# A change to a kernel

A Trainium2 kernel in Tile for eight cores. Each change is traced through the code before it is run; then its result is given, and at the end why.

## The inputs

From the reference program:

~~~python
kernel_name = 'mk_adj_preln_d1_adj_r2_3ef6f4'
~~~

The reference program's inputs, by name, type and shape, before any split over the cores:

~~~text
x: bfloat16 [2048, 512]
adj: bfloat16 [2048, 2048]
L0_gnn_W1: bfloat16 [512, 64]
L0_gnn_W2: bfloat16 [64, 64]
L0_gnn_W3: bfloat16 [512, 64]
L0_gnn_U1_0: bfloat16 [512, 512]
L0_gnn_U1_1: bfloat16 [512, 512]
L0_gnn_U2_0: bfloat16 [512, 512]
L0_gnn_U2_1: bfloat16 [512, 512]
L0_gnn_gamma: bfloat16 [512]
L0_gnn_beta: bfloat16 [512]
~~~

## The kernel

This version passes the check below.

~~~python
import math
from concourse import mybir
from concourse.libnrt import PhysicalAddress, get_dma_mask_from_physical, logical_to_physical_core_id
from concourse.masks import make_identity
F32 = mybir.dt.float32
BF16 = mybir.dt.bfloat16
ALU = mybir.AluOpType
ACTF = mybir.ActivationFunctionType
AX = mybir.AxisListType
N = 2048
D = 512
DA = 64
EPS = 1e-5
NIT = 10
NE = 7
ND = 1408
NC = 1536
FLOOR = 0.0999 / N
KW = 130
CUT = 320
GROUPS = [list(range(8))]
def input_shard_spec():
    rows = (("core_a", "core_b", "hbm"), None)
    return {"x": rows, "adj": rows}
def kernel(tc, ins, outs):
    nc = tc.nc
    x, adj, out = ins["x"], ins["adj"], outs[0]
    V, S, G, T = nc.vector, nc.scalar, nc.gpsimd, nc.tensor
    SYNC = mybir.DependencyInfo(mybir.DependencyClass.Sync, mybir.DependencyReason.DATA)
    E = mybir.EngineType
    with (
        tc.sbuf_pool(name="const", bufs=1) as cp,
        tc.sbuf_pool(name="work", bufs=2) as wp,
        tc.sbuf_pool(name="tiny", bufs=4) as tp,
        tc.psum_pool(name="psL", bufs=3) as psL,
        tc.psum_pool(name="psT", bufs=2) as psT,
        tc.manual_schedule(engines={E.PE, E.DVE, E.Activation, E.Pool}),
    ):
        def acc_tile(shape):
            return psL.tile(shape, F32, name="pl")
        def tr_tile(shape, dt=BF16):
            return psT.tile(shape, dt, name="pt")
        S.preload_act_table_set("natural_log_exp_and_others")
        warm_src = cp.tile([128, 512], BF16, name="warm_src")
        V.memset(warm_src[:], 0.0)
        x_sb = cp.tile([128, 2, D], BF16, name="x_sb")
        for t in range(2):
            nc.sync.dma_start(out=x_sb[:, t, :], in_=x[t * 128 : (t + 1) * 128, :])
        W1 = cp.tile([128, 4, DA], BF16, name="W1")
        WKQ = cp.tile([128, 4, 2 * DA], BF16, name="WKQ")
        W2 = cp.tile([DA, DA], BF16, name="W2")
        nc.sync.dma_start(out=WKQ[:, :, :DA], in_=ins["L0_gnn_W3"][:, :].rearrange("(k p) m -> p k m", p=128))
        nc.sync.dma_start(out=W1[:], in_=ins["L0_gnn_W1"][:, :].rearrange("(k p) m -> p k m", p=128))
        nc.sync.dma_start(out=W2[:], in_=ins["L0_gnn_W2"][:, :])
        gam = cp.tile([128, D], BF16, name="gam")
        bet = cp.tile([128, D], BF16, name="bet")
        ident = cp.tile([128, 128], BF16, name="ident")
        make_identity(nc, ident[:])
        eps_t = cp.tile([128, 1], F32, name="eps_t")
        G.memset(eps_t[:], EPS)
        ones = cp.tile([128, 128], BF16, name="ones")
        G.memset(ones[:], 1.0)
        oF = [[cp.tile([128, m, D], BF16, name="oF%d%d" % (t, m)) for m in (3, 4)] for t in range(2)]
        for o in oF[0] + oF[1]:
            G.memset(o[:], 0.0)
        def warm(src, count, wid=512):
            if count < 1:
                return
            pt = acc_tile([128, 512])
            for _ in range(count):
                T.matmul(pt[:, :wid], lhsT=src[:, :128], rhs=src[:, :wid], start=True, stop=True)
        def copy(eng, dst, src):
            if eng == "v":
                V.tensor_copy(out=dst, in_=src)
            else:
                S.activation(out=dst, in_=src, func=ACTF.Copy)
        def gather(dst, src, pat):
            with tc.collective(replica_groups=GROUPS, shared_outs=[dst], sems=1) as cc:
                (recv,) = cc.sems
                inc = cc.remote_dma_broadcast_einops(dst, src, remote_sem=recv, repeat=pat)
                cc.wait_inc(recv, inc, acquire=[dst])
        def rstd_of(mv, tag):
            rstd = wp.tile([128, 1], F32, name="rstd_" + tag)
            S.activation(out=rstd[:], in_=mv[:, 1:2], func=ACTF.Ln, bias=eps_t[:], scale=1.0)
            S.activation(out=rstd[:], in_=rstd[:], func=ACTF.Exp, scale=-0.5)
            return rstd
        warm(warm_src, 9)
        h = cp.tile([128, 2, D], BF16, name="h")
        hT = cp.tile([128, 4, 256], BF16, name="hT")
        w1t = cp.tile([DA, 4, 128], BF16, name="w1t")
        def bn(src, tag):
            st = wp.tile([128, 6], F32, name="st_" + tag)
            V.bn_stats(out=st[:], in_=src)
            return st
        def aggr(st, tag):
            mv = wp.tile([128, 2], F32, name="mv_" + tag)
            V.bn_aggr(out=mv[:], in_=st[:])
            return mv
        mv0 = aggr(bn(x_sb[:, 0, :], "a"), "a")
        mv1 = aggr(bn(x_sb[:, 1, :], "a"), "a")
        rstd0 = rstd_of(mv0, "a")
        rstd1 = rstd_of(mv1, "a")
        hn = wp.tile([128, D], BF16, name="hn")
        V.tensor_scalar(out=hn[:], in0=x_sb[:, 0, :], scalar1=mv0[:, 0:1], scalar2=rstd0[:], op0=ALU.subtract, op1=ALU.mult)
        nmr = wp.tile([128, 1], F32, name="nmr")
        V.tensor_scalar(out=nmr[:], in0=mv1[:, 0:1], scalar1=rstd1[:], scalar2=-1.0, op0=ALU.mult, op1=ALU.mult)
        V.tensor_scalar(out=h[:, 0, :], in0=hn[:], scalar1=0.0, scalar2=None, op0=ALU.max)
        S.activation(out=h[:, 1, :], in_=x_sb[:, 1, :], func=ACTF.Relu, scale=rstd1[:], bias=nmr[:])
        pw = tr_tile([DA, 4, 128])
        for k in range(4):
            T.transpose(pw[:, k, :], W1[:, k, :], ident[:])
        copy("v", w1t[:], pw[:])
        def transp(src2, dst, t):
            pt = tr_tile([128, 4, 128])
            for k in range(4):
                T.transpose(pt[:, k, :], src2[:, t, k * 128 : (k + 1) * 128], ident[:])
            return lambda eng: copy(eng, dst[:, :, t * 128 : (t + 1) * 128], pt[:])
        def proj(lo, eng):
            dst = cp.tile([DA, 256], BF16, name="pj%d" % lo)
            pk = acc_tile([DA, 256])
            for k in range(4):
                T.matmul(pk[:], lhsT=WKQ[:, k, lo : lo + DA], rhs=hT[:, k, :], start=(k == 0), stop=(k == 3))
            copy(eng, dst[:], pk[:])
            return dst
        adjT = cp.tile([128, 16, 256], BF16, name="adjT")
        warm(warm_src, 1)
        transp(h, hT, 0)("v")
        pw2 = acc_tile([128, 4, DA])
        for k in range(4):
            T.matmul(pw2[:, k, :], lhsT=w1t[:, k, :], rhs=W2[:], start=True, stop=True)
        copy("v", WKQ[:, :, DA:], pw2[:])
        transp(h, hT, 1)("s")
        kt = cp.tile([DA, 2, 128], BF16, name="kt")
        KT0 = [cp.tile([DA, 8, 128], BF16, name="KT0%d" % t) for t in range(2)]
        def key(t):
            pk = acc_tile([DA, 128])
            for k in range(4):
                T.matmul(pk[:], lhsT=WKQ[:, k, :DA], rhs=hT[:, k, t * 128 : (t + 1) * 128], start=(k == 0), stop=(k == 3))
            copy("v", kt[:, t, :], pk[:])
        hF = cp.tile([128, 16, D], BF16, name="hF")
        kqF = cp.tile([128, 16, KW], BF16, name="kqF")
        shared = [KT0[0][:], KT0[1][:], hF[:], kqF[:]]
        first_cc = tc.collective(replica_groups=GROUPS, shared_outs=shared, sems=4)
        cc = first_cc.__enter__()
        def share(i, src, pat):
            inc = cc.remote_dma_broadcast_einops(shared[i], src, remote_sem=cc.sems[i], repeat=pat)
            cc.wait_inc(cc.sems[i], inc, acquire=[shared[i]])
        key(0)
        share(0, kt[:, 0, :], "R p f -> S p R f")
        key(1)
        share(1, kt[:, 1, :], "R p f -> S p R f")
        share(2, h[:], "R p t d -> S p (R t) d")
        qt = proj(DA, "v")
        kq = cp.tile([128, 2, KW], BF16, name="kq")
        G.memset(kq[:], 1.0)
        lnf = cp.tile([128, 1], F32, name="lnf")
        G.memset(lnf[:, 0:1], 0.5 * math.log(FLOOR))
        tab = cp.tile([128, 2, NIT + 1], F32, name="tab")
        for n in range(NIT):
            G.memset(tab[:, 0, n : n + 1], 0.5 ** (n + 1))
            G.memset(tab[:, 1, n : n + 1], -(0.5 ** (n + 1)))
        G.memset(tab[:, 0, NIT : NIT + 1], 0.5 ** NIT)
        G.memset(tab[:, 1, NIT : NIT + 1], 0.0)
        def rows_kq(t, e):
            pk = tr_tile([128, 128], F32)
            for k in range(4):
                T.matmul(pk[:], lhsT=hT[:, k, t * 128 : (t + 1) * 128], rhs=WKQ[:, k, :], start=(k == 0), stop=(k == 3))
            copy(e, kq[:, t, :128], pk[:])
        def half_logits(qt, t, rhs):
            pl = acc_tile([128, 1024])
            for b in range(2):
                T.matmul(pl[:, b * 512 : (b + 1) * 512], lhsT=qt[:, t * 128 : (t + 1) * 128], rhs=rhs(b), start=True, stop=True)
            return pl
        class Row:
            def __init__(self, key):
                self.lead = key[1] == "0"
                self.P = cp.tile([128, N], BF16, name="P" + key[1])
                self.mx = wp.tile([128, 2], F32, name="mx")
                self.f = wp.tile([128, 1], F32, name="f")
                self.nm = [None, None]
                self.ss = wp.tile([128, 2], F32, name="ss")
                self.stot = wp.tile([128, 1], F32, name="stot")
                self.w = wp.tile([128, 1], F32, name="w")
                self.fac = wp.tile([128, 2, NIT + 1], F32, name="fac")
                self.df = wp.tile([128, NIT + 1], F32, name="df")
                self.th = wp.tile([128, 1], F32, name="th")
                self.lim = wp.tile([128, 1], F32, name="lim")
                self.half = [None, None]
            def max(self, c):
                r = V.reduce_max(out=self.mx[:, c : c + 1], in_=self.half[c][:], axis=AX.X)
                self.nm[c] = wp.tile([128, 1], F32, name="nm%d" % c)
                return V.tensor_scalar(out=self.nm[c][:], in0=self.mx[:, c : c + 1], scalar1=self.mx[:, 0:1], scalar2=-1.0, op0=ALU.max, op1=ALU.mult)
            def exp(self, c):
                S.activation(out=self.P[:, c * 1024 : (c + 1) * 1024], in_=self.half[c][:], func=ACTF.Exp,
                             bias=self.nm[c][:], scale=1.0, accum_out=self.ss[:, c : c + 1])
            def factor(self):
                S.activation(out=self.f[:], in_=self.mx[:, 0:1], func=ACTF.Exp, bias=self.nm[1][:], scale=1.0)
            def rescale(self):
                V.tensor_scalar(out=self.P[:, :1024], in0=self.P[:, :1024], scalar1=self.f[:], scalar2=None, op0=ALU.mult)
            def start(self):
                S.activation(out=self.w[:], in_=self.ss[:, 0:1], func=ACTF.Ln, scale=self.f[:], bias=self.ss[:, 1:2])
                S.activation(out=self.th[:], in_=self.w[:], func=ACTF.Exp, scale=0.5, bias=lnf[:, 0:1])
            def factors(self):
                S.activation(out=self.fac[:], in_=tab[:], func=ACTF.Exp, scale=self.w[:])
                G.tensor_tensor(out=self.df[:], in0=self.fac[:, 1, :], in1=self.fac[:, 0, :], op=ALU.subtract)
            def limits(self):
                G.tensor_scalar(out=self.w[:], in0=self.w[:], scalar1=math.log(FLOOR), scalar2=None, op0=ALU.add)
                G.tensor_scalar(out=self.stot[:], in0=self.ss[:, 0:1], scalar1=self.f[:], scalar2=self.ss[:, 1:2], op0=ALU.mult, op1=ALU.add)
                G.tensor_scalar(out=self.lim[:], in0=self.stot[:], scalar1=0.1, scalar2=None, op0=ALU.mult)
            def act(self, nd=ND, slack=True):
                self.nd = nd
                self.rl = tp.tile([128, 1], F32, name="rl")
                self.sg = tp.tile([128, 1], F32, name="sg")
                ja = wp.tile([128, N - 1280], BF16, name="ja")
                jb = wp.tile([128, N - 1280], BF16, name="jb")
                S.activation(out=jb[:, : N - nd], in_=self.P[:, nd:], func=ACTF.Sign, bias=self.th[:], scale=-1.0, accum_out=self.sg[:])
                S.activation(out=ja[:, : N - nd], in_=self.P[:, nd:], func=ACTF.Relu, bias=self.th[:], scale=-1.0, accum_out=self.rl[:])
                if not slack:
                    return
                u = tp.tile([128, 1], F32, name="u")
                G.tensor_scalar(out=u[:], in0=self.sg[:], scalar1=float(N - nd), scalar2=self.th[:], op0=ALU.add, op1=ALU.mult)
                self.u2 = tp.tile([128, 1], F32, name="u2")
                G.tensor_scalar(out=self.u2[:], in0=u[:], scalar1=-0.5, scalar2=self.lim[:], op0=ALU.mult, op1=ALU.add)
            def dve(self, cols):
                jv = wp.tile([128, N], BF16, name="jv")
                self.dr = tp.tile([128, 1], F32, name="dr")
                V.scalar_tensor_tensor(out=jv[:, :cols], in0=self.P[:, :cols], scalar=self.th[:], in1=self.P[:, :cols],
                                       op0=ALU.is_lt, op1=ALU.mult, accum_out=self.dr[:])
            def act_count(self, keep=False):
                self.sg = tp.tile([128, 1], F32, name="sg")
                self.room = tp.tile([128, 1], F32, name="room")
                self.jb = jb = cp.tile([128, 512], BF16, name="jw%d" % keep) if keep else wp.tile([128, N - 1280], BF16, name="jb")
                S.activation(out=jb[:, : N - NC], in_=self.P[:, NC:], func=ACTF.Sign, bias=self.th[:], scale=-1.0, accum_out=self.sg[:])
            def act_room(self):
                S.activation(out=self.room[:], in_=self.sg[:], func=ACTF.Identity, bias=self.goal[:], scale=-0.5)
            def dve_sum(self, op, dst):
                jv = wp.tile([128, N], BF16, name="jv")
                V.tensor_scalar(out=jv[:, :NC], in0=self.P[:, :NC], scalar1=self.th[:], scalar2=None, op0=op, op1=ALU.add, accum_out=dst[:])
            def turn(self, n):
                col = lambda name: tp.tile([128, 1], F32, name=name)
                c1, g, m1, t1, room, s, rt = (col(name) for name in ("c1", "g", "m1", "t1", "room", "s", "rt"))
                self.dve_sum(ALU.is_lt, c1)
                self.act(NC, False)
                S.activation(out=g[:], in_=self.sg[:], func=ACTF.Identity, scale=0.5, bias=c1[:])
                self.dve_sum(ALU.min, m1)
                yield
                G.tensor_scalar(out=t1[:], in0=g[:], scalar1=0.5 * (N - NC) - NC, scalar2=self.th[:], op0=ALU.add, op1=ALU.mult)
                G.tensor_scalar(out=room[:], in0=self.rl[:], scalar1=t1[:], scalar2=self.lim[:], op0=ALU.subtract, op1=ALU.add)
                self.dr = m1
                self.upd(n, room)
                self.goal = col("goal")
                yield
                V.tensor_tensor(out=s[:], in0=room[:], in1=m1[:], op=ALU.subtract)
                V.reciprocal(out=rt[:], in_=self.th[:])
                yield
                S.activation(out=self.goal[:], in_=s[:], func=ACTF.Identity, scale=rt[:], bias=g[:])
            def count(self):
                self.dr = tp.tile([128, 1], F32, name="dr")
                self.dve_sum(ALU.is_lt, self.dr)
            def slack(self):
                u3 = tp.tile([128, 1], F32, name="u3")
                G.tensor_tensor(out=u3[:], in0=self.u2[:], in1=self.rl[:], op=ALU.add)
                return u3
            def upd(self, n, room, eng=G):
                q = tp.tile([128, 1], F32, name="q")
                eng.tensor_scalar(out=q[:], in0=self.dr[:], scalar1=room[:], scalar2=self.df[:, n + 1 : n + 2], op0=ALU.is_le, op1=ALU.mult)
                eng.tensor_scalar(out=self.th[:], in0=q[:], scalar1=self.fac[:, 0, n + 1 : n + 2], scalar2=self.th[:], op0=ALU.add, op1=ALU.mult)
        class Filler:
            def __init__(self, gen):
                self.gen, self.pend, self.cols = gen(self), [], ND
            def later(self, d, fn, cols=ND):
                p = [d, fn, cols]
                self.pend.append(p)
                return p
            def done(self, p):
                while any(p is o for o in self.pend):
                    yield 1
            def slot(self, hold=False):
                for p in self.pend:
                    p[0] = max(p[0] - 1, hold)
                due = [p for p in self.pend if p[0] <= 0]
                self.pend = [p for p in self.pend if p[0] > 0]
                self.cols = max([p[2] for p in due], key=lambda c: abs(c - ND), default=ND)
                for p in due:
                    p[1]()
                if self.gen is not None and next(self.gen, 0) == 0:
                    self.gen = None
            def flush(self):
                while self.gen is not None or self.pend:
                    self.slot()
        def step(r, n, fill=None, hot=False, acted=False):
            nd = fill.cols if fill is not None else ND
            if n < NE - 1:
                if not acted:
                    r.act(nd)
                r.dve(nd)
                r.upd(n, r.slack())
            elif n < NE:
                r.rest = r.turn(n)
                next(r.rest)
                next(r.rest)
            else:
                r.act_count(hot)
                if n == NE:
                    next(r.rest)
                    next(r.rest, None)
                r.count()
                r.act_room()
                if not r.lead or n < NIT - 1:
                    r.upd(n, r.room)
            if fill is not None:
                fill.slot(n == NE - 1)
                if hot:
                    warm(r.jb, hot)
        def search(rows, fill, level):
            a, b = rows
            fill.cols = ND
            step(b, 0, fill, acted=True)
            for n in range(1, NIT):
                step(a, n, fill, 7 if n == NIT - 2 else 0)
                if n == NIT - 1:
                    level(True)
                step(b, n, fill)
            fill.flush()
        def mm(po, AT, t, X, at, js, first=0, last=15, cols=slice(None)):
            for j in js:
                T.matmul(po, lhsT=AT[:, j, t * 128 : (t + 1) * 128], rhs=X[:, at(j), cols], start=(j == first), stop=(j == last))
        def halves(ca, cb, heat, first, own, ahead, mid=(lambda: None,) * 3):
            ca.compare(0)
            ca.compare(1)
            ca.product(0)
            ca.compare(2)
            cb.level()
            ca.product(1)
            ahead(heat[0])
            ca.compare(3)
            ca.product(2)
            ca.product(3)
            ahead(heat[1])
            cb.spread()
            own()
            cb.compare(0)
            cb.compare(1)
            ca.sum(4)
            cb.product(0)
            first()
            ahead(heat[2])
            cb.compare(2)
            cb.product(1)
            ahead(heat[3])
            cb.compare(3)
            mid[0]()
            cb.product(2)
            mid[1]()
            cb.product(3)
            mid[2]()
            cb.sum(4)
        class Cut:
            def __init__(self, r, AT, t, po, X, sums=None):
                self.ms, self.due, self.cols = {}, [], slice(None)
                self.r, self.AT, self.t, self.po, self.X, self.sums = r, AT, t, po, X, sums
            def level(self, decide=False):
                r = self.r
                self.pt = pt = tr_tile([128, 128], F32)
                dg = [wp.tile([128, 128], BF16, name="dg%d" % i) for i in range(1 + decide)]
                if decide:
                    step = wp.tile([128, 128], BF16, name="step")
                    for d, f in ((step, r.df), (dg[0], r.fac[:, 0, :])):
                        V.tensor_scalar(out=d[:], in0=ident[:], scalar1=r.th[:], scalar2=f[:, NIT : NIT + 1], op0=ALU.mult, op1=ALU.mult)
                    V.scalar_tensor_tensor(out=dg[1][:], in0=r.dr[:].to_broadcast([128, 128]), scalar=r.room[:], in1=step[:], op0=ALU.is_le, op1=ALU.mult)
                else:
                    S.activation(out=dg[0][:], in_=ident[:], func=ACTF.Copy, scale=r.th[:])
                for i, d in enumerate(dg):
                    T.matmul(pt[:], lhsT=ones[:], rhs=d[:], start=(i == 0), stop=(i == decide))
                if decide:
                    warm(warm_src, 3)
            def spread(self, eng="s"):
                self.thb = wp.tile([128, 128], BF16, name="thb")
                copy(eng, self.thb[:], self.pt[:])
            def part(self, c):
                return self.AT[:, c * 4 : c * 4 + 4, self.t * 128 : (self.t + 1) * 128]
            def compare(self, c):
                self.ms[c] = wp.tile([128, 4, 128], BF16, name="m")
                V.tensor_tensor(out=self.ms[c][:], in0=self.part(c), in1=self.thb[:].unsqueeze(1).to_broadcast([128, 4, 128]), op=ALU.is_ge)
            def product(self, c):
                V.tensor_tensor(out=self.part(c), in0=self.ms[c][:], in1=self.part(c), op=ALU.mult)
                self.mul(c)
            def mul(self, c):
                mm(self.po, self.AT, self.t, self.X, at1, range(4 * c, 4 * c + 4), cols=self.cols)
                if self.sums is not None:
                    two = tp.tile([128, 2, 128], BF16, name="two%d" % self.t)
                    G.tensor_tensor(out=two[:], in0=self.part(c)[:, 0:2], in1=self.part(c)[:, 2:4], op=ALU.add)
                    self.due = self.due + [(two, c)]
            def sum(self, n):
                for two, c in self.due[:n]:
                    for i in range(2):
                        T.matmul(self.sums, lhsT=two[:, i], rhs=ones[:, 0:1], start=(c == 0 and i == 0), stop=(c == 3 and i == 1))
                self.due = self.due[n:]
        at0 = lambda j: j
        at1 = lambda j: (j % 8) * 2 + j // 8
        def prep(r, early=False):
            a, b = r
            if not early:
                b.exp(0)
            a.factor()
            a.exp(1)
            last = b.max(1)
            a.rescale()
            if not early:
                b.factor()
                b.rescale()
            a.start()
            a.dve(N)
            if early:
                b.factor()
                b.exp(0)
                b.rescale()
            b.exp(1)
            b.start()
            a.limits()
            a.factors()
            a.upd(0, a.lim)
            b.limits()
            b.act(ND)
            b.factors()
            return last
        ra, rb = Row("00"), Row("01")
        k0 = lambda t: (lambda b: KT0[t][:, 4 * b : 4 * b + 4, :])
        ra.half[0] = half_logits(qt, 0, k0(0))
        ra.half[1] = half_logits(qt, 0, k0(1))
        rb.half[0] = half_logits(qt, 1, k0(0))
        ra.max(0)
        ra.exp(0)
        rows_kq(0, "s")
        rows_kq(1, "s")
        share(3, kq[:], "R p t d -> S p (R t) d")
        first_cc.__exit__(None, None, None)
        ra.max(1)
        rb.max(0)
        rb.half[1] = half_logits(qt, 1, k0(1))
        prep((ra, rb), True)
        for t in range(2):
            turned = nc.sync.dma_start_transpose(out=adjT[:, :, t * 128 : (t + 1) * 128], in_=adj[t * 128 : (t + 1) * 128, :])
        U = {}
        late = []
        for nm in ("U1_1", "U2_1", "U1_0", "U2_0"):
            U[nm] = cp.tile([128, 4, D], BF16, name=nm)
            late.append(nc.sync.dma_start(out=U[nm][:], in_=ins["L0_gnn_" + nm][:, :].rearrange("(k p) m -> p k m", p=128)))
        late.append(nc.sync.dma_start(out=gam[:], in_=ins["L0_gnn_gamma"][:].unsqueeze(0).to_broadcast([128, D])))
        late.append(nc.sync.dma_start(out=bet[:], in_=ins["L0_gnn_beta"][:].unsqueeze(0).to_broadcast([128, D])))
        for i in late:
            tc.add_manual_dep(i.ins, turned.ins.name, SYNC, reason="the neighbours' columns first")
        rs = cp.tile([128, 2], F32, name="rs")
        rsum = cp.tile([128, 2], F32, name="rsum")
        Xf1 = cp.tile([128, 2, D], BF16, name="Xf1")
        Xf1T = cp.tile([128, 4, 256], BF16, name="Xf1T")
        wv = cp.tile([128, 2, D], BF16, name="wv")
        wF = cp.tile([128, 16, D], BF16, name="wF")
        def scaled(dst, po, sc):
            return lambda: S.activation(out=dst, in_=po[:], func=ACTF.Copy, scale=sc)
        def proj_mm(po, XT, t, Wt, first=True, last=True):
            for k in range(4):
                T.matmul(po[:], lhsT=XT[:, k, t * 128 : (t + 1) * 128], rhs=Wt[:, k, :], start=(first and k == 0), stop=(last and k == 3))
        def fill0(f):
            warm(rb.P, 8)
            pr = acc_tile([128, 2])
            for t in range(2):
                for j in range(16):
                    T.matmul(pr[:, t : t + 1], lhsT=adjT[:, j, t * 128 : (t + 1) * 128], rhs=ones[:, 0:1], start=(j == 0), stop=(j == 15))
            def norm():
                V.tensor_scalar(out=rsum[:], in0=pr[:], scalar1=1.0, scalar2=1e-12, op0=ALU.add, op1=ALU.max)
                V.reciprocal(out=rs[:], in_=rsum[:])
            f.later(2, norm)
            yield 1
            po, got, turned = {}, {}, {}
            def rows(t):
                po[t] = acc_tile([128, D])
                T.matmul(po[t][:], lhsT=ident[:], rhs=h[:, t, :], start=True, stop=False)
                for j in range(0, 16, 8):
                    mm(po[t][:], adjT, t, hF, at0, range(j, j + 8), first=-1)
                    if j:
                        got[t] = f.later(2, lambda: copy("s", Xf1[:, t, :], po[t][:]), 1536)
                    yield 1
            def turn(t):
                yield from f.done(got[t])
                e = transp(Xf1, Xf1T, t)
                turned[t] = f.later(2, lambda: e("v"), 1344)
            def out(t):
                yield from f.done(turned[t])
                po = acc_tile([128, D])
                proj_mm(po, Xf1T, t, U["U1_1"])
                turned[t] = f.later(1, scaled(wv[:, t, :], po, rs[:, t : t + 1]), 1568)
            yield from rows(0)
            yield from rows(1)
            yield from turn(0)
            yield 1
            yield from turn(1)
            yield from out(0)
            yield 1
            yield from out(1)
            yield from f.done(turned[1])
            gather(wF[:], wv[:], "R p t d -> S p (R t) d")
        AT0 = cp.tile([128, 16, 256], BF16, name="AT")
        nc.sync.dma_start_transpose(out=AT0[:, :, 0:128], in_=ra.P[:])
        nc.sync.dma_start_transpose(out=AT0[:, :, 128:256], in_=rb.P[:])
        f0 = Filler(fill0)
        pk = [acc_tile([128, KW]), None]
        cut = [Cut(r, AT0, t, pk[t] and pk[t][:], kqF) for t, r in enumerate((ra, rb))]
        search((ra, rb), f0, cut[0].level)
        cut[0].spread()
        kt1 = cp.tile([DA, 2, 128], BF16, name="kt1")
        qt1 = cp.tile([DA, 256], BF16, name="qt1")
        KT1 = [cp.tile([DA, 8, 128], BF16, name="KT1%d" % t) for t in range(2)]
        rows0 = (ra, rb)
        ra, rb = Row("10"), Row("11")
        ri0 = [cp.tile([128, 1], F32, name="ri0%d" % t) for t in range(2)]
        kq1 = [cp.tile([128, 128], BF16, name="kq1%d" % t) for t in range(2)]
        xb = cp.tile([128, 2, D], F32, name="xb")
        def kq_cols(t, e):
            pt = tr_tile([DA, 2, 128])
            T.transpose(pt[:, 0, :], kq1[t][:, :DA], ident[:])
            T.transpose(pt[:, 1, :], kq1[t][:, DA:], ident[:])
            copy(e, kt1[:, t, :], pt[:, 0, :])
            copy("s", qt1[:, t * 128 : (t + 1) * 128], pt[:, 1, :])
            gather(KT1[t][:], kt1[:, t, :], "R p f -> S p R f")
        def scale_kq(t):
            V.reciprocal(out=ri0[t][:], in_=pk[t][:, 128:129])
            V.tensor_scalar(out=kq1[t][:], in0=pk[t][:, :128], scalar1=ri0[t][:], scalar2=None, op0=ALU.mult)
        k1 = lambda t: (lambda b: KT1[t][:, 4 * b : 4 * b + 4, :])
        def second():
            for t in range(2):
                G.tensor_tensor(out=xb[:, t, :], in0=x_sb[:, t, :], in1=bet[:], op=ALU.add)
            pk[1] = acc_tile([128, KW])
            cut[1].po = pk[1][:]
        def exchange():
            scale_kq(0)
            kq_cols(0, "s")
        px = [acc_tile([128, D])]
        done = []
        def ahead(n):
            js = list(range(16))[len(done) :][:n]
            done.extend(js)
            mm(px[0][:], AT0, 0, hF, at1, js)
        halves(cut[0], cut[1], (3, 3, 2, 2), exchange, second, ahead)
        ra.half[0] = half_logits(qt1, 0, k1(0))
        scale_kq(1)
        ra.max(0)
        kq_cols(1, "s")
        ahead(4)
        ra.exp(0)
        up = [cp.tile([128, 1], F32, name="up%d" % t) for t in range(2)]
        di = [[cp.tile([128, 128], BF16, name="di%d%d" % (t, i)) for i in range(2)] for t in range(2)]
        for t in range(2):
            d = wp.tile([128, 128], F32, name="d")
            G.tensor_scalar(out=d[:], in0=ident[:], scalar1=rsum[:, t : t + 1], scalar2=None, op0=ALU.mult)
            G.tensor_copy(out=di[t][0][:], in_=d[:])
            G.tensor_tensor(out=di[t][1][:], in0=d[:], in1=di[t][0][:], op=ALU.subtract)
            G.tensor_tensor(out=up[t][:], in0=ri0[t][:], in1=rsum[:, t : t + 1], op=ALU.mult)
        rb.half[0] = half_logits(qt1, 1, k1(0))
        rb.max(0)
        ahead(16)
        Xa1 = cp.tile([128, 2, D], BF16, name="Xa1")
        S.activation(out=Xa1[:, 0, :], in_=px[0][:], func=ACTF.Copy, scale=up[0][:])
        ra.half[1] = half_logits(qt1, 0, k1(1))
        ra.max(1)
        rb.half[1] = half_logits(qt1, 1, k1(1))
        prep((ra, rb))
        px.append(tr_tile([128, D], F32))
        mm(px[1][:], AT0, 1, hF, at1, range(16))
        base = cp.tile([128, 2, D], F32, name="base")
        vv = cp.tile([128, 2, D], BF16, name="vv")
        vF = cp.tile([128, 16, D], BF16, name="vF")
        Xa1T = cp.tile([128, 4, 256], BF16, name="Xa1T")
        def fill1(f):
            def own(po, t):
                for i in range(2):
                    T.matmul(po[:], lhsT=di[t][i][:], rhs=h[:, t, :], start=(i == 0), stop=False)
                proj_mm(po, Xf1T, t, U["U1_0"], first=False, last=False)
                proj_mm(po, Xa1T, t, U["U2_0"], first=False, last=False)
                T.matmul(po[:], lhsT=ident[:], rhs=wv[:, t, :], start=False, stop=False)
            turned = []
            got = f.later(1, scaled(Xa1[:, 1, :], px[1], up[1][:]), 1568)
            for t in range(2):
                if t:
                    yield from f.done(got)
                e = transp(Xa1, Xa1T, t)
                turned.append(f.later(1, lambda e=e: e("v"), 1344))
                yield 1
            for t in range(2):
                yield from f.done(turned[t])
                po = acc_tile([128, D])
                proj_mm(po, Xa1T, t, U["U2_1"])
                sent = f.later(2, scaled(vv[:, t, :], po, rs[:, t : t + 1]), 1568)
                yield 1
            for t in range(2):
                po = acc_tile([128, D])
                own(po, t)
                yield 1
                if t == 0:
                    yield from f.done(sent)
                    gather(vF[:], vv[:], "R p t d -> S p (R t) d")
                for j in range(0, 16, 8):
                    mm(po[:], adjT, t, wF, at0, range(j, j + 8), first=-1)
                    yield 1
                put = scaled(base[:, t, :], po, rs[:, t : t + 1])
                if t == 0:
                    f.later(2, put, 1568)
            f.last = put
        AT1 = cp.tile([128, 16, 256], BF16, name="AT")
        nc.sync.dma_start_transpose(out=AT1[:, :, 0:128], in_=ra.P[:])
        nc.sync.dma_start_transpose(out=AT1[:, :, 128:256], in_=rb.P[:])
        f1 = Filler(fill1)
        cut = [Cut(r, AT1, t, None, vF) for t, r in enumerate((ra, rb))]
        search((ra, rb), f1, cut[0].level)
        cut[0].spread()
        f1.last()
        def to_root(cc, t, src):
            for arm in tc.SwitchCoreId([E.Pool], n=128):
                rank = arm.logical % 8
                phys = [logical_to_physical_core_id(arm.logical - rank + r, arm.node_id_4) for r in range(8)]
                mask = [get_dma_mask_from_physical(phys[r], phys[0]) for r in range(8)]
                if rank:
                    root = PhysicalAddress.from_phys(phys[0], node_id=arm.node_id_4)
                    cc.remote_dma(oF[t][rank > 3][:, (rank - 1) % 3 if rank < 4 else rank - 4, :], src[:], remote_sem=cc.sems[2 * t + (rank > 3)], pid=root.pnc, routing_id=root.rid, dma_engine_mask=mask[rank])
                else:
                    cc.wait_entry_barrier(synchronizes=[o[:] for o in oF[t]])
                    for g in range(2):
                        sl = slice(1, 4) if g == 0 else slice(4, 8)
                        cc.wait_inc(cc.sems[2 * t + g], sum(bin(m).count("1") for m in mask[sl]), acquire=[oF[t][g][:]])
        both = [acc_tile([128, 2, D]) for t in range(2)]
        sums = [p[:, 1, 0:1] for p in both]
        ri1 = [cp.tile([128, 1], F32, name="ri1%d" % t) for t in range(2)]
        y = [cp.tile([128, D], F32, name="y%d" % t) for t in range(2)]
        rest = acc_tile([128, D])
        parts = (slice(0, CUT), slice(CUT, D))
        po = [both[0][:, 0, :], both[1][:, 0, :CUT], rest[:, CUT:]]
        for t in range(2):
            cut[t].po, cut[t].sums = po[t], sums[t]
        cut[1].cols = parts[0]
        st = [wp.tile([128, 6], F32, name="st_b"), cp.tile([128, 2, 6], F32, name="st2")]
        o_sb = [cp.tile([128, D], BF16, name="o%d" % t) for t in range(2)]
        def inverse(t):
            V.reciprocal(out=ri1[t][:], in_=sums[t])
        def join(t, src, cols=slice(None)):
            V.scalar_tensor_tensor(out=y[t][:, cols], in0=src, scalar=ri1[t][:], in1=base[:, t, cols], op0=ALU.mult, op1=ALU.add)
        def centre(t, mv):
            V.scalar_tensor_tensor(out=y[t][:], in0=y[t][:], scalar=mv[:, 0:1], in1=gam[:], op0=ALU.subtract, op1=ALU.mult)
        def close(t, rstd):
            V.scalar_tensor_tensor(out=o_sb[t][:], in0=y[t][:], scalar=rstd[:], in1=xb[:, t, :], op0=ALU.mult, op1=ALU.add)
        def ship(cc, t):
            to_root(cc, t, o_sb[t])
            rows = out[:, :].rearrange("(r t p) d -> p t r d", t=2, p=128)[:, t]
            nc.scalar.dma_start(out=rows[:, 0], in_=o_sb[t][:])
            nc.sync.dma_start(out=rows[:, 1:4], in_=oF[t][0][:])
            nc.sync.dma_start(out=rows[:, 4:], in_=oF[t][1][:])
        halves(cut[0], cut[1], (0, 0, 0, 0), lambda: None, lambda: None, lambda n: None,
               (lambda: inverse(0), lambda: join(0, po[0]), lambda: V.bn_stats(out=st[0][:], in_=y[0][:])))
        mm(po[2], AT1, 1, vF, at1, range(16), cols=parts[1])
        inverse(1)
        with tc.collective(replica_groups=GROUPS, shared_outs=[o[:] for p in oF for o in p], sems=4) as cc:
            mv = aggr(st[0], "b")
            rstd = rstd_of(mv, "b")
            centre(0, mv)
            join(1, po[1], parts[0])
            close(0, rstd)
            V.bn_stats(out=st[1][:, 0, :], in_=y[1][:, parts[0]])
            ship(cc, 0)
            join(1, po[2], parts[1])
            V.bn_stats(out=st[1][:, 1, :], in_=y[1][:, parts[1]])
            mv = aggr(st[1], "b")
            rstd = rstd_of(mv, "b")
            centre(1, mv)
            close(1, rstd)
            ship(cc, 1)
~~~

## The check

Each version is built for the chip and then run in the instruction-level simulator with its race detector on. The run must end, and the outputs must be finite and agree with the reference within bounds. A version can fail by a data race, a semaphore race, a deadlock, NaN or inf, wrong values, a read of memory that it has not written, or a refusal by the build. The simulator fills memory that was never written with NaN and refuses most reads of bytes that still belong to an earlier tile. Tile gives a tile its slot at its first write; tiles of one tag take their slots in the order in which the code first writes them, while other ready work may be reordered; a deadlock over slots is found when the kernel is built.

## Change 1, to the kernel above

~~~diff
--- before.py
+++ after.py
@@ -17,7 +17,7 @@
 NC = 1536
 FLOOR = 0.0999 / N
 KW = 130
-CUT = 320
+CUT = 192
 GROUPS = [list(range(8))]
 def input_shard_spec():
     rows = (("core_a", "core_b", "hbm"), None)
@@ -153,6 +153,8 @@
         qt = proj(DA, "v")
         kq = cp.tile([128, 2, KW], BF16, name="kq")
         G.memset(kq[:], 1.0)
+        vF = cp.tile([128, 16, D + 2], BF16, name="vF")
+        G.memset(vF[:, :, D:], 1.0)
         lnf = cp.tile([128, 1], F32, name="lnf")
         G.memset(lnf[:, 0:1], 0.5 * math.log(FLOOR))
         tab = cp.tile([128, 2, NIT + 1], F32, name="tab")
@@ -325,7 +327,7 @@
         def mm(po, AT, t, X, at, js, first=0, last=15, cols=slice(None)):
             for j in js:
                 T.matmul(po, lhsT=AT[:, j, t * 128 : (t + 1) * 128], rhs=X[:, at(j), cols], start=(j == first), stop=(j == last))
-        def halves(ca, cb, heat, first, own, ahead, mid=(lambda: None,) * 3):
+        def halves(ca, cb, heat, first, own, ahead):
             ca.compare(0)
             ca.compare(1)
             ca.product(0)
@@ -341,7 +343,6 @@
             own()
             cb.compare(0)
             cb.compare(1)
-            ca.sum(4)
             cb.product(0)
             first()
             ahead(heat[2])
@@ -349,12 +350,32 @@
             cb.product(1)
             ahead(heat[3])
             cb.compare(3)
+            cb.product(2)
+            cb.product(3)
+        def last_halves(ca, cb, mid):
+            ca.compare(0)
+            ca.compare(1)
+            ca.product(0)
+            ca.compare(2)
+            cb.level()
+            ca.product(1)
+            ca.compare(3)
+            ca.product(2)
+            ca.product(3)
+            cb.spread()
+            cb.compare(0)
+            cb.compare(1)
+            cb.compare(3)
+            cb.product(0, mul=False)
+            cb.product(3, G, False)
+            cb.compare(2)
+            ca.sum(4)
+            cb.mul(0)
+            cb.product(1)
             mid[0]()
             cb.product(2)
             mid[1]()
-            cb.product(3)
-            mid[2]()
-            cb.sum(4)
+            cb.mul(3)
         class Cut:
             def __init__(self, r, AT, t, po, X, sums=None):
                 self.ms, self.due, self.cols = {}, [], slice(None)
@@ -380,11 +401,12 @@
             def part(self, c):
                 return self.AT[:, c * 4 : c * 4 + 4, self.t * 128 : (self.t + 1) * 128]
             def compare(self, c):
-                self.ms[c] = wp.tile([128, 4, 128], BF16, name="m")
+                self.ms[c] = wp.tile([128, 4, 128], BF16, name="m", bufs=4)
                 V.tensor_tensor(out=self.ms[c][:], in0=self.part(c), in1=self.thb[:].unsqueeze(1).to_broadcast([128, 4, 128]), op=ALU.is_ge)
-            def product(self, c):
-                V.tensor_tensor(out=self.part(c), in0=self.ms[c][:], in1=self.part(c), op=ALU.mult)
-                self.mul(c)
+            def product(self, c, eng=V, mul=True):
+                eng.tensor_tensor(out=self.part(c), in0=self.ms[c][:], in1=self.part(c), op=ALU.mult)
+                if mul:
+                    self.mul(c)
             def mul(self, c):
                 mm(self.po, self.AT, self.t, self.X, at1, range(4 * c, 4 * c + 4), cols=self.cols)
                 if self.sums is not None:
@@ -569,7 +591,6 @@
         mm(px[1][:], AT0, 1, hF, at1, range(16))
         base = cp.tile([128, 2, D], F32, name="base")
         vv = cp.tile([128, 2, D], BF16, name="vv")
-        vF = cp.tile([128, 16, D], BF16, name="vF")
         Xa1T = cp.tile([128, 4, 256], BF16, name="Xa1T")
         def fill1(f):
             def own(po, t):
@@ -598,7 +619,7 @@
                 yield 1
                 if t == 0:
                     yield from f.done(sent)
-                    gather(vF[:], vv[:], "R p t d -> S p (R t) d")
+                    gather(vF[:, :, :D], vv[:], "R p t d -> S p (R t) d")
                 for j in range(0, 16, 8):
                     mm(po[:], adjT, t, wF, at0, range(j, j + 8), first=-1)
                     yield 1
@@ -628,15 +649,14 @@
                         sl = slice(1, 4) if g == 0 else slice(4, 8)
                         cc.wait_inc(cc.sems[2 * t + g], sum(bin(m).count("1") for m in mask[sl]), acquire=[oF[t][g][:]])
         both = [acc_tile([128, 2, D]) for t in range(2)]
-        sums = [p[:, 1, 0:1] for p in both]
+        sums = [both[0][:, 1, 0:1], both[1][:, 0, D - CUT : D - CUT + 1]]
         ri1 = [cp.tile([128, 1], F32, name="ri1%d" % t) for t in range(2)]
         y = [cp.tile([128, D], F32, name="y%d" % t) for t in range(2)]
         rest = acc_tile([128, D])
-        parts = (slice(0, CUT), slice(CUT, D))
-        po = [both[0][:, 0, :], both[1][:, 0, :CUT], rest[:, CUT:]]
-        for t in range(2):
-            cut[t].po, cut[t].sums = po[t], sums[t]
-        cut[1].cols = parts[0]
+        parts = (slice(CUT, D), slice(0, CUT))
+        po = [both[0][:, 0, :], both[1][:, 0, : D - CUT], rest[:, :CUT]]
+        cut[0].po, cut[0].sums, cut[0].cols = po[0], sums[0], slice(0, D)
+        cut[1].po, cut[1].cols = both[1][:, 0, : D - CUT + 1], slice(CUT, D + 1)
         st = [wp.tile([128, 6], F32, name="st_b"), cp.tile([128, 2, 6], F32, name="st2")]
         o_sb = [cp.tile([128, D], BF16, name="o%d" % t) for t in range(2)]
         def inverse(t):
@@ -653,14 +673,14 @@
             nc.scalar.dma_start(out=rows[:, 0], in_=o_sb[t][:])
             nc.sync.dma_start(out=rows[:, 1:4], in_=oF[t][0][:])
             nc.sync.dma_start(out=rows[:, 4:], in_=oF[t][1][:])
-        halves(cut[0], cut[1], (0, 0, 0, 0), lambda: None, lambda: None, lambda n: None,
-               (lambda: inverse(0), lambda: join(0, po[0]), lambda: V.bn_stats(out=st[0][:], in_=y[0][:])))
+        last_halves(cut[0], cut[1], (lambda: inverse(0), lambda: join(0, po[0])))
         mm(po[2], AT1, 1, vF, at1, range(16), cols=parts[1])
-        inverse(1)
+        V.bn_stats(out=st[0][:], in_=y[0][:])
         with tc.collective(replica_groups=GROUPS, shared_outs=[o[:] for p in oF for o in p], sems=4) as cc:
             mv = aggr(st[0], "b")
             rstd = rstd_of(mv, "b")
             centre(0, mv)
+            inverse(1)
             join(1, po[1], parts[0])
             close(0, rstd)
             V.bn_stats(out=st[1][:, 0, :], in_=y[1][:, parts[0]])
~~~

### Trace

1. The hunks in order, effects only.
 - `CUT` goes from 320 to 192.
 - `vF` moves up to just after `G.memset(kq...)`, becomes [128, 16, 514] bf16, and its columns 512 and 513 get 1.0 on Pool.
 - `halves` loses `mid`, `ca.sum(4)` and `cb.sum(4)`. A new `last_halves` has its own order, splits `cb`'s products 0 and 3 from their matmuls, and puts product 3 on Pool.
 - Tag "m" in `wp` gets `bufs=4`; `product` gains `eng` and `mul`.
 - The old `vF` allocation goes, and the gather targets `vF[:, :, :D]`.
 - `sums[1]`, `parts`, `po`, `cut[*].po/cols/sums` change. `cut[1].sums` is now None.
 - The last call site changes; `bn_stats` of `y[0]` and `inverse(1)` move later.

2. Who writes the bytes read as `vF[:, at1(j), 192:513]`? Columns 192..511 come from `gather(vF[:, :, :D], vv[:], ...)`, whose `wait_inc` acquires that slice. Column 512 comes from `G.memset(vF[:, :, D:], 1.0)`, which covers all 16 rows. `fill1`, `Cut(r, AT1, t, None, vF)` and the last `mm` all name this same tile, so no read finds unwritten bytes. `cut[0]` reads `slice(0, D)` and the tail reads 0:192, both inside the gathered part.

3. Can the remote writes touch the ones? A row is 514 × 2 = 1028 bytes and the broadcast covers the first 1024. In the pattern `(R t) d`, the 16 rows split as 8 × 2; for one R the destination is p, t (step 514), d (step 1), with partitions in dim 0 only. Rows t = 0 and 1 occupy bytes 0..1023 and 1028..2051; bytes 1024..1027 are skipped. The runs stay inside the tensor. The increment is whatever the call returns as `inc`, so no constant has to match a changed descriptor shape. The body of `remote_dma_broadcast_einops` is not printed; the shape handed to it is an ordinary strided slice.

4. Do the PSUM pieces fit and line up? `both[1]` is two banks of 512 fp32. `cut[1].po` is `both[1][:, 0, :321]`, one bank, and the moving slice 192:513 is also 321 columns. Output columns 0..319 hold features 192..511 and column 320 holds the ones product, which is `D - CUT = 320`, the index in `sums[1]`. `po[1]` is the first 320, joined into `parts[0] = slice(192, 512)`, 320 wide. `po[2] = rest[:, :192]` joins `parts[1] = slice(0, 192)`. All widths agree.

5. Accumulation flags for `cb`: `mm` starts at j = 0 and stops at j = 15. PE receives `cb.mul(0)` (j 0..3, start), product 1 (4..7), product 2 (8..11), `cb.mul(3)` (12..15, stop). The start comes first and the stop last. By the Trainium skill's PSUM page, the first matmul clears the whole bank's bits; only this group lives in bank 0 of `both[1]`, and the row sum is now inside the same instruction. For `ca`, the row sum stays in bank 1 of `both[0]`, apart from the products in bank 0.

6. Does the Pool product read or overwrite something live? `cb.product(3, G, False)` reads `ms[3]`, written by `cb.compare(3)` one call before DVE's `cb.product(0, ...)`, and rewrites `AT1[:, 12:16, 128:256]`. Its earlier reader is that same compare. The DVE work beside it touches j 0..11 of that half. `cb.mul(3)` follows it in code, so the RAW edge is recorded by the tile tracker across Pool and PE. Operands are bf16 SBUF tensors, same shape [128, 4, 128]; GPSIMD has no PSUM operand here.

7. Slots of "m", four of 1024 bytes. `ca` compares 0, 1, 2, 3 take four; `cb` compares 0, 1, 3, 2 are first written in that code order. `cb.compare(2)` reuses the fourth, whose last reader is `ca.product(3)`, earlier on DVE. None waits on the Pool product. In layer 0's `halves` at most three are live, so that closes too.

8. Can the queues lock? DVE: all of `ca`, `cb` compares 0, 1, 3, product 0, compare 2, product 1, `inverse(0)`, product 2, `join(0)`. `inverse(0)` needs PE's `ca.sum(4)`, which needs Pool's four `two0` adds, which need `ca` products already behind DVE. Pool's queue has those adds ahead of `cb.product(3)`, which needs `cb.compare(3)`, in turn needing ACT's `spread`, fed by PE's level matmul. That matmul sits before `ca`'s later products on PE and waits only for ACT's `dg`. Every edge points back in code order. `two0` has four slots in `tp` and four are live until `sum(4)`: exactly enough.

9. Removed calls: in layer 0 `sums` is None, so `due` is empty and `ca.sum(4)` and `cb.sum(4)` did nothing; `mid` was empty lambdas. `cb.product(2)` and `product(3)` are kept there. In layer 1 `cb.sum(4)` is replaced by column 320, and `ca.sum(4)` is kept in `last_halves`.

10. Moved reads: `bn_stats(st[0])` follows `join(0, po[0])`, which wrote `y[0]`, and precedes `aggr(st[0])`. `inverse(1)` writes `ri1[1]` before `join(1, po[1], parts[0])`. It reads `both[1]` bank 0 after `cb.mul(3)`; PE then writes only `rest`, another slot, so engines share no bank unordered. The two statistics pieces are 320 and 192 wide, the same counts as before in the other column order.

11. Space: "m" adds 2 × 1024 = 2048 bytes and `vF` adds 64. `two1` (512 × 4 = 2048 bytes) is no longer made, as `cut[1].sums` is None. Net growth is 64 bytes, small even against a listed sum near 194 KiB of about 208 KiB. PSUM pools are unchanged: three slots of two banks and two of one, eight in all.

12. Numbers: the denominator of the second half was a sum of bf16 pair sums from Pool; now it is an fp32 accumulation of the same masked bf16 weights times 1.0. The result can only come closer to the reference.

13. Weighing: no failing line was found. The riskiest new access is the 321-column read that mixes gathered bytes with the ones; it closes on `G.memset(vF[:, :, D:], 1.0)` and on the gather's `acquire`. What remains open is unprinted builder behaviour for a sliced shared output and the per-tile `bufs=4`. The forecast is that the check should pass.

Verdict before the run: it passes the check (chance of passing: 84 in 100).

### Result

The version passed the check.

## Why change 1 passed

A near version deadlocked:

~~~text
concourse.bass_interp.DeadlockException: Deadlock detected!
Tile m_1528 (needed by I-1529, InstTensorTensor from kernel.py::405) is waiting for a slot of tag 'm' (without tag= or offset=, a tile's tag is its name) of pool 'work' (bufs=2); all of that tag's slots are held by m_1524, m_1526.
If the tiles on a line above must be live at the same time, raise bufs= for their tag or give some of them another tag.
Core 0, ins I-1530, InstTensorTensor from kernel.py::407 deadlocked waiting for instruction I-1529, InstTensorTensor from kernel.py::405 to start in instruction I-1530
[cut]
~~~

From that version to this one:

~~~diff
--- before.py
+++ after.py
@@ -402,5 +402,5 @@
                 return self.AT[:, c * 4 : c * 4 + 4, self.t * 128 : (self.t + 1) * 128]
             def compare(self, c):
-                self.ms[c] = wp.tile([128, 4, 128], BF16, name="m")
+                self.ms[c] = wp.tile([128, 4, 128], BF16, name="m", bufs=4)
                 V.tensor_tensor(out=self.ms[c][:], in0=self.part(c), in1=self.thb[:].unsqueeze(1).to_broadcast([128, 4, 128]), op=ALU.is_ge)
             def product(self, c, eng=V, mul=True):
~~~

The place most likely to break is the new order in `last_halves`. `cb.compare(0)`, `cb.compare(1)` and `cb.compare(3)` are all written before `cb.product(0, mul=False)`, the first reader that frees any of their tiles. Three tiles of tag "m" are therefore live at once. The kernel runs under `tc.manual_schedule` with DVE listed, so the products cannot move ahead of the third compare.

`name="m", bufs=4` keeps this right, because `cb.compare(3)` finds a slot without waiting for a later DVE instruction.

The near version differs only by that argument. Its message says `m_1528`, needed by I-1529, waits while `m_1524` and `m_1526` hold both slots (`bufs=2`), and I-1530 waits for I-1529 to start. Line 405 is in `compare` and line 407 in `product`, and only for `cb` in `last_halves` do three compares precede a product: the holders are `cb`'s compares 0 and 1, I-1529 is compare 3 and I-1530 is `cb.product(0)`. The product that would free a slot sits behind the compare that needs it. The rule comes from the message: tiles of one tag that must be live together need that many slots.

After product 0 the live tiles are 1 and 3, then 2 joins them, so the count never passes three. A version with three slots was not run. In the kernel before the change, each third compare followed a product, so two slots were enough.

On a chip. No chip run of this version is shown, and a pass in the simulator leaves that open.

The trace in hindsight. Step 7 decided it, with step 8: the slots of "m" close under `bufs=4`, and DVE's order holds no cycle.

Step 7's "In layer 0's `halves` at most three are live" holds but is a loose bound. There `compare(0)`, `compare(1)`, `product(0)`, `compare(2)`, `product(1)`, `compare(3)` keep two live; the three occur in `last_halves`, for `cb`. Step 7 never says that two slots would deadlock.

Step 11's "listed sum near 194 KiB" rests on no listing and is too high: the tags of the three SBUF pools add up to about 186 KiB; its growth figures, 2048 and 64 added and 2048 removed, recount correctly. Step 12's "can only come closer" is a guess, not shown by the run.

The pass settles step 13's open points on the sliced shared output and the per-tile `bufs=4` for build and simulator.

To carry over. When products are deferred behind further compares on a manually scheduled engine, count the most tiles of that tag that are live at once at any point of the written order, and check that `bufs` is at least that number.
